# A change to a kernel

A Trainium2 kernel in raw Bass. Each change is traced through the code before it is run; then its result is given, and at the end why.

## The inputs

From the reference program:

~~~python
kernel_name = 'mk_gnn_resnorm_d4_gnn_r32_ee6f84'
~~~

The reference program's inputs, by name, type and shape:

~~~text
x: float32 [2048, 64]
src: int32 [65536]
dst: int32 [65536]
edge_attr_16: float32 [65536, 16]
L0_gnn_Wq: float32 [64, 64]
L0_gnn_bq: float32 [64]
L0_gnn_Wk: float32 [64, 64]
L0_gnn_bk: float32 [64]
L0_gnn_Wv: float32 [64, 64]
L0_gnn_bv: float32 [64]
L0_gnn_Wo: float32 [64, 64]
L0_gnn_bo: float32 [64]
L0_gnn_pos_enc: float32 [125, 4, 16]
L1_gnn_W_l: float32 [64, 64]
L1_gnn_b_l: float32 [64]
L1_gnn_W_r: float32 [64, 64]
L1_gnn_b_r: float32 [64]
L1_gnn_W_e: float32 [64, 16]
L1_gnn_att: float32 [1, 8, 8]
L1_gnn_bias: float32 [64]
L1_gnn_gamma: float32 [64]
L1_gnn_beta: float32 [64]
L2_gnn_W1: float32 [128, 128]
L2_gnn_b1: float32 [128]
L2_gnn_W2: float32 [128, 64]
L2_gnn_b2: float32 [64]
L3_gnn_w_neigh: float32 [64, 64]
L3_gnn_w_self: float32 [64, 64]
L3_gnn_b_self: float32 [64]
~~~

## The kernel

This version passes the check below. Parts that the changes do not touch are left out, as marked.

~~~python
import concourse.bass as bass
from concourse import mybir
from contextlib import ExitStack
F32 = mybir.dt.float32
BF16 = mybir.dt.bfloat16
I32 = mybir.dt.int32
ALU = mybir.AluOpType
ACT = mybir.ActivationFunctionType
AX = mybir.AxisListType
N = 2048
E = 65536
C = 64
P = 128
NB = N // P
G = 4
EC = G * P
NCH = E // EC
NQ = NCH + NB
NT = NQ + 2
KVOL = 125
NI = -(-N // KVOL)
H0, D0 = 4, 16
H1, D1 = 8, 8
ED = 16
HID = 128
NG = P // H1
KG = NQ * G // NG
# ... lines 28 to 33 stand in the diff
def build(nc, io, out):
    ctx = ExitStack()
    with ctx:
        def sb(name, shape, dt=F32):
            return ctx.enter_context(nc.sbuf_tensor(name, shape, dt))
        sems = {}
        def S(name):
# ... lines 41 to 50 stand in the diff
        zeros = sb("zeros", [1, 512])
        col_i = sb("col_i", [P, NT], I32)
        col_f = sb("col_f", [P, NT])
        part_i = sb("part_i", [P, 1], I32)
        part_f = sb("part_f", [P, 1])
# ... lines 56 to 64 left out
        w1a = sb("w1a", [C, HID])
        w1b = sb("w1b", [C + 1, HID])
        w2 = sb("w2", [HID, C])
        web = sb("web", [G * ED, G, C])
        pos = sb("pos", [KVOL, C])
# ... lines 70 to 73 left out
        sq = sb("sq", [P, NB * HID])
        st1 = sb("st1", [P, NB])
        st2 = sb("st2", [P, NB])
        st3 = sb("st3", [P, NB])
# ... lines 78 to 108 stand in the diff
        wgt = sb("wgt", [P, G * C])
        attn = sb("attn", [P, G * H0])
        atr = [sb(f"atr{s}", [P, G * ED]) for s in range(GS)]
        atT = [sb(f"atT{s}", [G * ED, P]) for s in range(SLOTS)]
        lg = sb("lg", [P, NQ * G * H1])
        lgT = sb("lgT", [P, TL])
# ... lines 115 to 130 stand in the diff
            if isinstance(m, int) and m < 0:
                return
            eng.wait_ge(S(name), m + 1)
        def steps(eng, body):
            for s in range(GS):
                body(s, s, 0)
            with eng.Fori(1, NQ // GS) as i:
                for s in range(GS):
                    body(i * GS + s, s, i)
        def counted(eng):
            seen = {}
            def wait_next(name):
                seen[name] = seen.get(name, 0) + 1
                eng.wait_ge(S(name), seen[name])
# ... lines 145 to 147 left out
        def _(sp):
            wait_next = counted(sp)
            def load(dst, src, name):
                sp.dma_start(dst, src).then_inc(S(name), 16)
            load(dst_i[:, :], io["dst"].rearrange("(c e) -> c e", e=EC), "dst_in")
            load(src_i[:, :], io["src"].rearrange("(c e) -> c e", e=EC), "src_in")
            load(x[:, :, :], io["x"].rearrange("(b p) c -> p b c", p=P), "x_in")
            weights = [
# ... lines 156 to 158 left out
                (wo[:, :], io["L0_gnn_Wo"]), (pos[:, :], io["L0_gnn_pos_enc"].rearrange("k h d -> k (h d)")),
                (wraw[:, 0:C], io["L1_gnn_W_l"]), (wraw[:, C:2 * C], io["L1_gnn_W_r"]),
                (wraw[:, 2 * C:3 * C], io["L3_gnn_w_neigh"]), (wraw[:, 3 * C:4 * C], io["L3_gnn_w_self"]),
                (split(weraw[:, :], ED), io["L1_gnn_W_e"][:, None, :].to_broadcast([C, G, ED])), (wlr[C:C + 1, 0:C], io["L1_gnn_b_l"][None, :]),
# ... lines 163 to 166 left out
            spread = [io["L0_gnn_bo"], io["L1_gnn_att"].rearrange("a h c -> (a h c)"), io["L1_gnn_bias"],
                      io["L1_gnn_gamma"], io["L1_gnn_beta"], io["L2_gnn_b2"]]
            weights += [(vecs[:, i, :], v[None, :].to_broadcast([P, C])) for i, v in enumerate(spread)]
# ... lines 170 to 180 stand in the diff
            attrs = io["edge_attr_16"].rearrange("(c j p) k -> p c j k", j=G, p=P)
            def attr(q, s, i):
                c = sp.value_load(ctab[0:1, bass.ds(q, 1)], min_val=0, max_val=NCH - 1)
                done(sp, "l1_tr", q - GS)
                load(atr[s].ap().rearrange("p (o j k) -> p o j k", o=1, j=G), attrs[:, bass.ds(c, 1), :, :],
# ... lines 186 to 195 stand in the diff
            def respill(q, s, i):
                done(sp, "l1b_pay", q - GS)
                load(g64[s], spill_dram[:, bass.ds(q, 1), :].rearrange("p o c -> p (o c)"), f"l1b_rows{s}")
# ... lines 199 to 210 stand in the diff
            wait_next = counted(pool)
            pool.iota(col_i[:, :], pattern=[[1, NT]], base=0, channel_multiplier=0).then_inc(S("iota"), 1)
            pool.iota(part_i[:, :], pattern=[[0, 1]], base=0, channel_multiplier=1).then_inc(S("iota"), 1)
            pool.memset(ident[:, :], 0.0).then_inc(S("pool_set"), 1)
            pool.memset(gmask[:, :], 1.0).then_inc(S("pool_set"), 1)
            pool.wait_ge(S("pool_set"), 2)
            pool.affine_select(out=ident[:, :], in_=ident[:, :], compare_op=ALU.not_equal, fill=1.0, base=0,
                               pattern=[[-1, P]], channel_multiplier=1).then_inc(S("ident"), 1)
            pool.affine_select(out=gmask[:, :], in_=gmask[:, :], compare_op=ALU.is_ge, fill=0.0, base=0,
                               pattern=[[-ED, G]], channel_multiplier=1).then_inc(S("pool_set"), 1)
            pool.wait_ge(S("pool_set"), 3)
            pool.affine_select(out=gmask[:, :], in_=gmask[:, :], compare_op=ALU.is_ge, fill=0.0, base=ED - 1,
                               pattern=[[ED, G]], channel_multiplier=-1).then_inc(S("gmask"), 1)
            def gather(layer, table, dst, used):
                def turn(t):
                    for u in range(2):
                        for r in range(IXQ):
                            q = (2 * t + u) * IXQ + r
                            s = r % GS
                            if r == 0:
                                pool.wait_ge(S(f"{layer}_idx"), 2 * t + u + 1)
                            if r == IXQ - 1:
                                if not (isinstance(t, int) and u == 0):
                                    for z in range(GS):
                                        pool.wait_ge(S(f"{layer}_rows{z}"), (2 * t + u) * (16 * G * IXQ // GS))
                                pool.tensor_copy(idx[1 - u][:, :],
                                                 srcI[:, bass.ds(((2 * t + u) + 1) * IXQ * G, IXQ * G)]) \
                                    .then_inc(S(f"{layer}_idx"), 1)
                            done(pool, used, q - GS)
                            if layer == "l1" and not (isinstance(t, int) and u == 0):
                                pool.wait_ge(S(f"l1_spill{s}"), (2 * t + u) * 16)
                            pool.nop(nofuse=True)
                            for j in range(G):
                                pool.indirect_dma_start(dst(s, j), None, table[:, :],
# ... lines 245 to 251 stand in the diff
                turn(0)
                with pool.Fori(1, NQ // (2 * IXQ)) as t:
                    turn(t)
            def wide(s, j):
                return gat[s][:, j, :]
# ... lines 257 to 264 stand in the diff
            gather("l2", a_dram, wide, "l2_z")
            pool.wait_ge(S("x3_out"), 16)
            gather("l3", x3_dram, slim, "l3_sum")
        @block.tensor
        def _(pe):
            wait_next = counted(pe)
            def transpose_nodes(src, width, made):
                for b in range(NB):
                    last = pe.transpose(top[0:width, b * P:(b + 1) * P], src(b), ident[:, :])
                last.then_inc(S(made), 1)
            def project(dst, lhs, weight, width, name=None, start=True, stop=True):
                for b in range(NB):
                    last = pe.matmul(dst(b), lhs[:, b * P:(b + 1) * P], weight, start=start, stop=stop,
                                     skip_group_check=True)
                if name:
                    last.then_inc(S(name), 1)
            def zero_sums():
                wait_next("sums_free")
# ... lines 283 to 294 stand in the diff
                b = block_of(q)
# ... lines 296 to 304 stand in the diff
                wait_rows()
                done(pe, f"{layer}_oh", q)
                for j in range(G):
                    last = pe.matmul(acc[:, bass.ds(b * P, width)], oh[s % SLOTS][:, j, :], rhs(s, j),
# ... lines 309 to 315 stand in the diff
                    last = pe.matmul(ps[:, r * G + j, 0:NT], ids[:, j * P:(j + 1) * P], selF[:, :],
# ... lines 317 to 322 stand in the diff
            for k in range(4):
                pe.transpose(ps[0:C, 0, k * C:(k + 1) * C], wraw[:, k * C:(k + 1) * C], ident[0:C, 0:C])
            pe.matmul(ps[0:G * ED, 1, 0:C], weraw[:, :], ident[0:C, 0:C],
                      start=True, stop=True).then_inc(S("wt_ps"), 1)
            transpose_nodes(lambda b: x[:, b, :], C, "xT_ps")
            wait_next("wt_made")
# ... lines 329 to 345 stand in the diff
            transpose_nodes(lambda b: h[:, b, :], C, "aggT_ps")
            wait_next("aggT_made")
            project(lambda b: acc[:, b * C:(b + 1) * C], aggT[0:C, :], wo[:, :], C, "proj_ps")
            wait_next("x_made")
            transpose_nodes(lambda b: x[:, b, :], C, "xT_ps")
            wait_next("xT_made")
            project(lambda b: acc[:, b * P:(b + 1) * P], xT, wlr[:, :], P, "proj_ps")
            def take1(q, s, i):
                pe.wait_ge(S(f"l1_attr{s}"), i * 16 + 16)
                done(pe, "l1_z", q - SLOTS)
                pe.nop(nofuse=True)
                pe.transpose(ga[s % SLOTS][0:G * ED, 2 * P:3 * P], atr[s][:, :], ident[:, :]).then_inc(S("l1_tr"), 1)
                b = block_of(q)
                done(pe, "l1_atT", q)
                pe.matmul(ga[s % SLOTS][:, 0:G * C], atT[s % SLOTS][:, :], web[:, :, :].rearrange("p j c -> p (j c)"),
# ... lines 361 to 375 stand in the diff
            bank = 0
            for by_tile in (brk, run):
                for k in range(0, KG, 4):
                    done(pe, "bank_out", bank - 8)
                    for j in range(4):
                        last = pe.transpose(ps[:, bank % 8, j * P:(j + 1) * P], by_tile[:, (k + j) * P:(k + j + 1) * P],
                                            ident[:, :])
# ... lines 383 to 386 left out
            for k in range(4):
                last = pe.matmul(ps[0:1, k, 0:P], ends[:, k:k + 1], ident[:, :], start=True, stop=True)
# ... lines 389 to 394 left out
            for n, k in enumerate(range(0, KG, 4)):
                done(pe, "ex_out", n - 8)
                for j in range(4):
                    last = pe.transpose(ps[:, n % 8, j * P:(j + 1) * P], lgT[:, (k + j) * P:(k + j + 1) * P],
                                        ident[:, :])
# ... lines 400 to 402 left out
            def step1b(q, s, i):
                sum_rows("l1b", q, s, lambda s, j: pay[s % SLOTS][:, j, 0:C + H1], C + H1, lambda: done(pe, "l1b_pay", q))
            steps(pe, step1b)
            wait_next("x_made")
            transpose_nodes(lambda b: x[:, b, :], C, "xT_ps")
            wait_next("xT_made")
# ... lines 409 to 418 stand in the diff
            wait_next("agg_made")
            transpose_nodes(lambda b: rows[:, b * P:(b + 1) * P], HID, "aggT_ps")
# ... lines 421 to 425 left out
            def step3(q, s, i):
                sum_rows("l3", q, s, lambda s, j: g64[s][:, j * C:(j + 1) * C], C,
                         lambda: pe.wait_ge(S(f"l3_rows{s}"), i * 16 * G + 16 * G))
            steps(pe, step3)
# ... lines 430 to 433 left out
            for b in range(NB):
                pe.matmul(acc[:, b * C:(b + 1) * C], aggT[0:C, b * P:(b + 1) * P], wns[0:C, 0:C],
                          start=True, stop=False, skip_group_check=True)
                last = pe.matmul(acc[:, b * C:(b + 1) * C], xT[:, b * P:(b + 1) * P], wns[:, C:2 * C],
                                 start=False, stop=True, skip_group_check=True)
            last.then_inc(S("proj_ps"), 1)
        @block.scalar
        def _(act):
            wait_next = counted(act)
            def copy_banks(dst, width, ready, made):
                wait_next(ready)
                for k in range(4):
                    last = act.activation(dst[0:width, k * 512:(k + 1) * 512], ps[0:width, 4 + k, :], ACT.Copy)
                last.then_inc(S(made), 1)
            def root(dst, src):
                wait_next("square_sum")
                act.activation(dst, src, ACT.Sqrt).then_inc(S("root"), 1)
            copy_banks(xT, C, "xT_ps", "xT_made")
# ... lines 452 to 457 stand in the diff
            def attrs(q, s, i):
                done(act, "l1_tr", q)
                done(act, "l1_ga", q - SLOTS)
                act.activation(atT[s % SLOTS][:, :], ga[s % SLOTS][0:G * ED, 2 * P:3 * P], ACT.Copy).then_inc(S("l1_atT"), 1)
            steps(act, attrs)
            attrs(NQ, 0, NQ // GS)
            bank = 0
            for dst in (keyT, lgT):
                for k in range(0, KG, 4):
                    done(act, "bank_in", bank)
                    act.activation(dst[:, k * P:(k + 4) * P], ps[:, bank % 8, :], ACT.Copy) \
# ... lines 469 to 471 left out
            act.activation(lgT[:, :], lgT[:, :], ACT.Exp).then_inc(S("ex_made"), 1)
            for n, k in enumerate(range(0, KG, 4)):
# ... lines 474 to 491 left out
        def _(v):
            wait_next = counted(v)
            chain = [0]
            def link(ins):
                chain[0] += 1
                ins.then_inc(S("vector_chain"), 1)
                v.wait_ge(S("vector_chain"), chain[0])
            def over(vec, k):
                return vec[:, k:k + 1, :].to_broadcast([P, NB, C])
            def per_row(t, width=C):
                return t[:, :, None].to_broadcast([P, NB, width])
            v.memset(ones[:, :], 1.0)
# ... lines 504 to 506 left out
            v.memset(pay[0][:, :, C:C + 1], 1.0)
            v.memset(pay[1][:, :, C:C + 1], 1.0)
            v.wait_ge(S("iota"), 2)
            v.tensor_copy(col_f[:, :], col_i[:, :])
            link(v.tensor_copy(part_f[:, :], part_i[:, :]))
            link(v.tensor_single_scalar(notfirst[:, :], part_f[:, :], 0.0, op=ALU.is_gt))
            v.wait_ge(S("dst_in"), 16)
            link(v.tensor_single_scalar(blk[:, :], dst_i[:, 0:1], 7, op=ALU.arith_shift_right))
# ... lines 515 to 537 stand in the diff
                last = v.tensor_copy(split(dstK[:, :], G)[:, :, j], ps[:, G + j, 0:NT])
            link(last)
            link(v.tensor_tensor(split(dstL[:, :], G), split(dstK[:, :], G),
                                 bqb[:, :, None].to_broadcast([P, NT, G]), ALU.subtract))
            v.memset(srcI[:, NT * G:(NQ + IXQ) * G], 0)
            v.tensor_single_scalar(pen[:, :], dstL[:, :], 0.0, op=ALU.is_ge)
            link(v.tensor_single_scalar(prod[:, 0:0 + 512], dstL[:, 0:512], float(P), op=ALU.is_lt))
            link(v.tensor_tensor(pen[:, 0:512], pen[:, 0:512], prod[:, 0:512], ALU.mult))
            rest = NT * G - 512
# ... lines 547 to 552 stand in the diff
            v.wait_ge(S("gmask"), 1)
            for j in range(G):
                last = v.tensor_scalar(web[:, j, :], ps[0:G * ED, 1, 0:C], gmask[:, j:j + 1], None, ALU.mult)
            last.then_inc(S("wt_made"), 1)
            def normalise(dst, src, parts, heads):
                w = heads * D0
                link(v.tensor_tensor(sq[0:parts, 0:w], src, src, ALU.mult))
                link(v.reduce_sum(nrm[0:parts, 0:heads], split(sq[0:parts, 0:w], D0), AX.X))
# ... lines 561 to 564 left out
                link(v.tensor_tensor(split(dst, D0), split(src, D0),
                                     nrm[0:parts, 0:heads, None].to_broadcast([parts, heads, D0]), ALU.mult))
            wait_next("qkv_ps")
# ... lines 568 to 590 stand in the diff
                v.tensor_tensor(oh[s % SLOTS][:, :, :], col_f[:, None, 0:P].to_broadcast([P, G, P]),
# ... lines 592 to 611 stand in the diff
                link(v.tensor_single_scalar(st1[:, :], st1[:, :], 1.0 / C, op=ALU.mult))
                link(v.tensor_tensor(h[:, :, :], h[:, :, :], per_row(st1), ALU.subtract))
                link(v.tensor_tensor(split(sq[:, 0:NB * C], C), h[:, :, :], h[:, :, :], ALU.mult))
                link(v.reduce_sum(st2[:, :], split(sq[:, 0:NB * C], C), AX.X))
                v.tensor_scalar(st2[:, :], st2[:, :], 1.0 / C, 1e-5, ALU.mult, ALU.add).then_inc(S("square_sum"), 1)
                wait_next("root")
                link(v.reciprocal(st3[:, :], st2[:, :]))
                if gamma is None:
                    v.tensor_tensor(dst, h[:, :, :], per_row(st3), ALU.mult).then_inc(S("x_made"), 1)
                    return
                link(v.tensor_tensor(h[:, :, :], h[:, :, :], per_row(st3), ALU.mult))
                link(v.tensor_tensor(h[:, :, :], h[:, :, :], over(vecs, VGAMMA), ALU.mult))
                link(v.tensor_tensor(h[:, :, :], h[:, :, :], over(vecs, VBETA), ALU.add))
                link(v.tensor_single_scalar(h[:, :, :], h[:, :, :], 0.0, op=ALU.max))
            done(v, "l0_sum", NQ - 1)
            accb = split(acc, P)
            v.tensor_copy(cnt[:, :], accb[:, :, C])
            v.tensor_copy(h[:, :, :], accb[:, :, 0:C]).then_inc(S("agg_made"), 1)
# ... lines 630 to 633 left out
            link(v.tensor_tensor(h[:, :, :], split(acc[:, 0:NB * C], C), over(vecs, VBO), ALU.add))
            link(v.scalar_tensor_tensor(out=h[:, :, :], in0=x[:, :, :], scalar=2.0, in1=h[:, :, :],
                                        op0=ALU.mult, op1=ALU.add))
# ... lines 637 to 645 stand in the diff
                done(v, "l1_z", q)
                v.scalar_tensor_tensor(out=lky[:, :], in0=prod[:, 0:G * C], scalar=0.2, in1=prod[:, 0:G * C],
                                       op0=ALU.mult, op1=ALU.max).then_inc(S("l1_lky"), 1)
                done(v, "l1_lky", q)
                v.tensor_tensor(split(wgt[:, :], C), split(lky[:, :], C),
                                vecs[:, VATT:VATT + 1, :].to_broadcast([P, G, C]), ALU.mult) \
# ... lines 652 to 658 stand in the diff
                return t.rearrange("p (g k) -> p g k", g=NG)[:, :, :, None].to_broadcast([P, NG, KG, H1])
            def by_tile(t):
                return t.rearrange("p (k g h) -> p g k h", g=NG, h=H1)
            v.tensor_copy(by_tile(brk[:, 0:TL]), by_group(dstK[:, 0:NQ * G]))
            v.tensor_tensor(by_tile(run[:, :]), lg[:, :].rearrange("p (g k h) -> p g k h", g=NG, h=H1),
                            by_group(pen[:, 0:NQ * G]), ALU.add).then_inc(S("l1_logits"), 1)
            done(v, "bank_out", KG // 4 - 1)
            v.memset(brk[:, 0:1], 0.0)
            v.memset(brk[:, TL:TL + 1], 0.0)
            link(v.tensor_tensor(brk[:, 1:TL], keyT[:, 1:TL], keyT[:, 0:TL - 1], ALU.is_equal))
            link(v.tensor_scalar(brk[:, 1:TL], brk[:, 1:TL], -1.0, BIG, ALU.add, ALU.mult))
            done(v, "bank_out", 2 * KG // 4 - 1)
            def scan_right(src, initial):
                link(v.tensor_tensor_scan(out=run[:, :], data0=brk[:, 0:TL], data1=src, initial=initial,
                                          op0=ALU.add, op1=ALU.max))
            def scan_left(src, initial):
# ... lines 675 to 681 left out
            v.tensor_copy(ends[:, 1:2], run[:, 0:1]).then_inc(S("ends_made"), 1)
# ... lines 683 to 701 left out
            link(v.tensor_tensor_scan(out=crow[0:1, SAME, ::-1], data0=crow[0:1, T0, ::-1],
                                      data1=crow[0:1, T1, ::-1], initial=-BIG, op0=ALU.add, op1=ALU.max))
            for o, k in ((CR, WHOLE), (CL, SAME)):
                last = v.tensor_copy(crow[0:1, o, :].rearrange("p (g h) -> p h g", h=H1), row(k))
            last.then_inc(S("carry_made"), 1)
            wait_next("carry_ps")
            for k in range(2):
                last = v.tensor_copy(carry[:, k:k + 1], ps[:, 4 + k, 0:1])
            link(last)
            scan_right(lgT[:, :], carry[:, 0:1])
            link(v.tensor_copy(keyT[:, :], run[:, :]))
            scan_left(keyT[:, :], carry[:, 1:2])
            v.tensor_tensor(lgT[:, :], lgT[:, :], run[:, :], ALU.subtract).then_inc(S("shift_made"), 1)
            v.memset(sq[:, 0:1], 0.0).then_inc(S("sums_free"), 1)
            done(v, "ex_out", KG // 4 - 1)
            def step1b(q, s, i):
                onehot("l1b", q, s)
# ... lines 719 to 729 stand in the diff
            link(v.tensor_single_scalar(split(den, H1), accb[:, :, C:C + H1], 1e-16, op=ALU.add))
            link(v.reciprocal(den, den))
            v.tensor_copy(h[:, :, :], accb[:, :, 0:C])
            link(v.memset(sq[:, 0:1], 0.0))
            hh = h[:, :, :].rearrange("p b c -> p (b c)")
            link(v.tensor_tensor(split(hh, D1), split(hh, D1), den[:, :, None].to_broadcast([P, NB * H1, D1]),
                                 ALU.mult))
            link(v.tensor_tensor(h[:, :, :], h[:, :, :], over(vecs, VBIAS), ALU.add))
            link(v.tensor_tensor(h[:, :, :], h[:, :, :], x[:, :, :], ALU.add))
            norm(None, gamma=True)
            link(v.tensor_tensor(h[:, :, :], h[:, :, :], x[:, :, :], ALU.add))
# ... lines 741 to 755 stand in the diff
            v.tensor_copy(rows[:, 0:NB * HID], acc).then_inc(S("agg_made"), 1)
            link(v.tensor_tensor(h[:, :, :], over(vecs, VB2), per_row(cnt), ALU.mult))
            wait_next("proj_ps")
            link(v.tensor_tensor(h[:, :, :], h[:, :, :], split(acc[:, 0:NB * C], C), ALU.add))
            link(v.tensor_tensor(h[:, :, :], h[:, :, :], per_row(rdeg), ALU.mult))
            link(v.tensor_tensor(h[:, :, :], h[:, :, :], x[:, :, :], ALU.add))
            norm(x[:, :, :])
            v.memset(sq[:, 0:1], 0.0).then_inc(S("sums_free"), 1)
            def step3(q, s, i):
                onehot("l3", q, s)
            steps(v, step3)
            done(v, "l3_sum", NQ - 1)
            v.tensor_tensor(h[:, :, :], accb[:, :, 0:C], per_row(rdeg), ALU.mult).then_inc(S("agg_made"), 1)
            wait_next("proj_ps")
            v.wait_ge(S("x3_out"), 16)
# ... lines 771 to 791 left out
~~~

## The check

Each version is built for the chip and then run in the instruction-level simulator with its race detector on. The run must end, and the outputs must be finite and agree with the reference within bounds. A version can fail by a data race, a semaphore race, a deadlock, NaN or inf, wrong values, a read of memory that it has not written, or a refusal by the build. The simulator fills memory that was never written with NaN and refuses most reads of bytes that still belong to an earlier tile.

## Change 1, to the kernel above

~~~diff
--- before.py
+++ after.py
@@ -28,6 +28,7 @@
 TL = KG * P
 IXQ = 4
 NW = 26
+WHOLE_NUMBERS = 1.5 * 2 ** 23
 BIG = 1e30
 SLOTS = 2
 GS = 4
@@ -41,10 +42,10 @@
             if name not in sems:
                 sems[name] = ctx.enter_context(nc.semaphore(name))
             return sems[name]
-        kpv_dram = nc.dram_tensor("kpv_table", (N, 2 * C), F32, kind="Internal").ap()
         xl_dram = nc.dram_tensor("xl_table", (N, C), F32, kind="Internal").ap()
         a_dram = nc.dram_tensor("a_table", (N, HID), F32, kind="Internal").ap()
         x3_dram = nc.dram_tensor("x3_table", (N, C), F32, kind="Internal").ap()
+        ids_dram = nc.dram_tensor("step_ids", (NT, 3 * EC), BF16, kind="Internal").ap()
         spill_dram = nc.dram_tensor("xl_rows", (P, NQ, G * C), F32, kind="Internal").ap()
         ident = sb("ident", [P, P])
         ones = sb("ones", [P, P])
@@ -78,31 +79,31 @@
         nrm = sb("nrm", [P, NB * H1])
         xT = sb("xT", [C + 1, N])
         aggT = sb("aggT", [P, N])
-        tab = sb("tab", [P, NB * HID])
-        rows = sb("rows", [P, NI * HID])
+        tab3 = sb("tab3", [P, 3, NB * HID], BF16)
         cnt = sb("cnt", [P, NB])
         rdeg = sb("rdeg", [P, NB])
         kvn = sb("kvn", [NI, 2 * C])
+        kvn3 = sb("kvn3", [NI, 3, 2 * C], BF16)
+        pos3 = sb("pos3", [KVOL, 3, C], BF16)
         blk = sb("blk", [P, 1], I32)
         qc = sb("qc", [P, 2])
         cqb = sb("cqb", [P, NT])
         bqb = sb("bqb", [P, NT])
         selF = sb("selF", [P, NT])
-        sel = sb("sel", [P, NT], BF16)
-        dhi = sb("dhi", [P, EC], BF16)
-        dlo = sb("dlo", [P, EC], BF16)
+        begun = sb("begun", [P, NT])
+        qcol = sb("qcol", [P, 4])
         btab = sb("btab", [P, NT], I32)
         ctab = sb("ctab", [P, NT], I32)
-        nb = sb("nb", [P, NT])
         srcI = sb("srcI", [P, (NQ + IXQ) * G], I32)
         dstK = sb("dstK", [P, NT * G])
         dstL = sb("dstL", [P, NT * G])
         pen = sb("pen", [P, NT * G])
         idx = [sb(f"idx{s}", [P, IXQ * G], I32) for s in range(2)]
+        idb = [sb(f"idb{s}", [P, EC], BF16) for s in range(GS)]
         gat = [sb(f"gat{s}", [P, G, HID]) for s in range(GS)]
         g64 = [gat[s][:, 0:G // 2, :].rearrange("p j c -> p (j c)") for s in range(GS)]
         oh = [sb(f"oh{s}", [P, G, P]) for s in range(SLOTS)]
-        ohT = [sb(f"ohT{s}", [P, EC]) for s in range(SLOTS)]
+        ohT = [sb(f"ohT{s}", [P, 3 * EC], BF16) for s in range(SLOTS)]
         pay = [sb(f"pay{s}", [P, G, HID]) for s in range(SLOTS)]
         prod = sb("prod", [P, G * HID])
         lky = sb("lky", [P, G * C])
@@ -115,16 +116,21 @@
         keyT = sb("keyT", [P, TL])
         brk = sb("brk", [P, TL + 1])
         run = sb("run", [P, TL])
-        dst_i, src_i, tmp_i = (run[:, k * EC:(k + 1) * EC].bitcast(I32) for k in range(3))
-        dst_f, src_f = (keyT[:, k * EC:(k + 1) * EC] for k in range(2))
+        dst_i, src_i = (run[:, k * EC:(k + 1) * EC].bitcast(I32) for k in range(2))
+        dst_f, src_f, k_f, i_f = (keyT[:, k * EC:(k + 1) * EC] for k in range(4))
+        idrow = [lgT[:, k * 3 * EC // 2:(k + 1) * 3 * EC // 2].bitcast(BF16) for k in range(2)]
+        idb0 = [lgT[:, (2 + k) * 3 * EC // 2:(3 + k) * 3 * EC // 2].bitcast(BF16) for k in range(GS)]
+        tab = brk[:, 0:NB * HID]
+        rows = keyT[:, 0:NB * HID]
         ends = sb("ends", [P, 4])
         crow = sb("crow", [1, 12, P])
         carry = sb("carry", [P, 2])
         ps = ctx.enter_context(nc.psum_tensor("ps", [P, 8, 512], F32))
         acc = ps[:, 0:4, :].rearrange("p a b -> p (a b)")
         top = ps[:, 4:8, :].rearrange("p a b -> p (a b)")
-        bc = [ps[:, 4 + s, :] for s in range(SLOTS)]
+        kv = [ps[:, 4 + s, :] for s in range(SLOTS)]
         ga = [ps[:, 6 + s, :] for s in range(SLOTS)]
+        halves = ((0, P), (P, NT - P))
         def split(ap, width):
             return ap.rearrange("p (b c) -> p b c", c=width)
         def done(eng, name, m):
@@ -170,11 +176,15 @@
             assert len(weights) == NW
             for dst, src in weights:
                 load(dst, src, "w_in")
-            wait_next("kpv_made")
-            whole = N // KVOL
-            load(kpv_dram[0:whole * KVOL, :].rearrange("(i k) c -> k i c", k=KVOL),
-                 split(rows[0:KVOL, 0:whole * HID], HID), "kpv_out")
-            load(kpv_dram[whole * KVOL:N, :], rows[0:N - whole * KVOL, whole * HID:NI * HID], "kpv_out")
+            def bring_ids(layer, q, s, dst, width):
+                done(sp, f"{layer}_ohT", q - GS)
+                load(dst, ids_dram[bass.ds(q, 1), 0:width].to_broadcast([P, width]), f"{layer}_ids{s}")
+            wait_next("idrow_made")
+            load(ids_dram[0:P, :], idrow[0], "ids_out")
+            load(ids_dram[P:NT, :], idrow[1][0:NT - P, :], "ids_out")
+            sp.wait_ge(S("ids_out"), 32)
+            steps(sp, lambda q, s, i: bring_ids("l0", q, s, idb0[s], 3 * EC))
+            bring_ids("l0", NQ, 0, idb0[0], 3 * EC)
             wait_next("xl_made")
             load(xl_dram.rearrange("(b p) c -> p b c", p=P), split(rows[:, 0:NB * C], C), "xl_out")
             wait_next("steps_made")
@@ -186,10 +196,12 @@
                      f"l1_attr{s}")
             def attr_and_spill(q, s, i):
                 attr(q, s, i)
+                bring_ids("l1", q, s, idb[s][:, :], EC)
                 sp.wait_ge(S(f"l1_rows{s}"), i * 16 * G + 16 * G)
                 load(spill_dram[:, bass.ds(q, 1), :].rearrange("p o c -> p (o c)"), g64[s], f"l1_spill{s}")
             steps(sp, attr_and_spill)
             attr(NQ, 0, NQ // GS)
+            bring_ids("l1", NQ, 0, idb[0][:, :], EC)
             for s in range(GS):
                 sp.wait_ge(S(f"l1_spill{s}"), 16 * NQ // GS)
             wait_next("l1_logits")
@@ -199,12 +211,14 @@
             steps(sp, respill)
             wait_next("a_made")
             load(a_dram.rearrange("(b p) c -> p b c", p=P), split(rows[:, 0:NB * HID], HID), "a_out")
+            steps(sp, lambda q, s, i: bring_ids("l2", q, s, idb[s][:, :], EC))
+            bring_ids("l2", NQ, 0, idb[0][:, :], EC)
             for _ in range(3):
                 wait_next("x_made")
             load(x3_dram.rearrange("(b p) c -> p b c", p=P), x[:, :, :], "x3_out")
             wait_next("x_made")
             load(out.rearrange("(b p) c -> p b c", p=P), x[:, :, :], "result_out")
-            for name, n in (("result_out", 1), ("kpv_out", 2), ("xl_out", 1), ("a_out", 1), ("x3_out", 1)):
+            for name, n in (("result_out", 1), ("ids_out", 2), ("xl_out", 1), ("a_out", 1), ("x3_out", 1)):
                 sp.wait_ge(S(name), 16 * n)
         @block.gpsimd
         def _(pool):
@@ -245,7 +259,7 @@
                                                         bass.IndirectOffsetOnAxis(
                                                             idx[u][:, r * G + j:r * G + j + 1], 0)) \
                                     .then_inc(S(f"{layer}_rows{s}"), 16)
-                if layer != "l0":
+                if layer != "l1":
                     last = f"l{int(layer[1]) - 1}"
                     pool.wait_ge(S(f"{last}_idx"), NQ // IXQ + 1)
                 pool.tensor_copy(idx[0][:, :], srcI[:, 0:IXQ * G]).then_inc(S(f"{layer}_idx"), 1)
@@ -257,8 +271,6 @@
             def slim(s, j):
                 return g64[s][:, j * C:(j + 1) * C]
             wait_next("steps_made")
-            pool.wait_ge(S("kpv_out"), 32)
-            gather("l0", kpv_dram, wide, "l0_pay")
             pool.wait_ge(S("xl_out"), 16)
             gather("l1", xl_dram, slim, "l1_z")
             pool.wait_ge(S("a_out"), 16)
@@ -283,12 +295,6 @@
                 for k in range(4):
                     pe.matmul(ps[:, k, :], zeros[0:1, 0:P], zeros[0:1, :], start=True, stop=True,
                               skip_group_check=True)
-            def spread_targets(layer, q, s):
-                done(pe, f"{layer}_ohT", q - SLOTS)
-                for part in (dhi, dlo):
-                    last = pe.matmul(bc[s % SLOTS], sel[:, bass.ds(q, 1)].to_broadcast([P, P]), part[:, :],
-                                     start=part is dhi, stop=part is dlo)
-                last.then_inc(S(f"{layer}_bc"), 1)
             def block_of(q):
                 return pe.value_load(btab[0:1, bass.ds(q, 1)], min_val=0, max_val=NB - 1)
             def take_targets(layer, q, s, width, used):
@@ -296,9 +302,10 @@
                 done(pe, f"{layer}_ohT", q)
                 done(pe, used, q - SLOTS)
                 for j in range(G):
-                    last = pe.matmul(ga[s % SLOTS][:, j * width:(j + 1) * width],
-                                     ohT[s % SLOTS][:, j * P:(j + 1) * P],
-                                     tab[:, bass.ds(b * width, width)], start=True, stop=True)
+                    for part in range(3):
+                        last = pe.matmul(ga[s % SLOTS][:, j * width:(j + 1) * width],
+                                         ohT[s % SLOTS][:, j * P:(j + 1) * P],
+                                         tab3[:, part, bass.ds(b * width, width)], start=part == 0, stop=part == 2)
                 last.then_inc(S(f"{layer}_ga"), 1)
             def sum_rows(layer, q, s, rhs, width, wait_rows):
                 b = block_of(q)
@@ -309,7 +316,10 @@
                                      start=False, stop=True, skip_group_check=True)
                 last.then_inc(S(f"{layer}_sum"), 1)
             wait_next("begun_made")
-            pe.matmul(ps[:, 0, 0:NT], ones[:, :], selF[:, :], start=True, stop=True).then_inc(S("begun_ps"), 1)
+            pe.matmul(ps[:, 0, 0:NT], ones[:, :], begun[:, :], start=True, stop=True)
+            for k, (a, n) in enumerate(halves):
+                last = pe.matmul(ps[0:n, 1, k:k + 1], begun[:, a:a + n], ones[:, 0:1], start=True, stop=True)
+            last.then_inc(S("begun_ps"), 1)
             wait_next("sel_made")
             for r, ids in enumerate((src_f, dst_f)):
                 for j in range(G):
@@ -317,6 +327,11 @@
                                      start=True, stop=True)
             last.then_inc(S("ids_ps"), 1)
             wait_next("steps_made")
+            for k, (a, n) in enumerate(halves):
+                for r, ids in enumerate((dst_f, k_f, i_f)):
+                    last = pe.matmul(ps[0:n, 3 * k + r, :], selF[:, a:a + n], ids, start=True, stop=True)
+            last.then_inc(S("idrow_ps"), 1)
+            wait_next("idrow_made")
             wait_next("ident")
             pe.wait_ge(S("w_in"), 16 * NW)
             pe.wait_ge(S("x_in"), 16)
@@ -329,17 +344,25 @@
             wait_next("xT_made")
             project(lambda b: acc[:, b * C:(b + 1) * C], xT, wq[:, :], C)
             pe.matmul(ps[0:NI, 2, 0:2 * C], xT[:, 0:NI], wkv[:, :], start=True, stop=True).then_inc(S("qkv_ps"), 1)
-            wait_next("kvn_made")
-            for i in range(NI):
-                o = top[0:KVOL, i * HID:(i + 1) * HID] if i < NB else ps[0:KVOL, 3, 0:HID]
-                last = pe.matmul(o, ident[0:NI, i:i + 1].to_broadcast([NI, KVOL]), kvn[:, :], start=True, stop=True)
-            last.then_inc(S("kpv_ps"), 1)
+            wait_next("tables_made")
             zero_sums()
-            spread_targets("l0", 0, 0)
+            def take_sources(q, s):
+                done(pe, "l0_ohT", q)
+                done(pe, "l0_kv", q - SLOTS)
+                for j in range(G):
+                    o = kv[s % SLOTS][:, j * HID:(j + 1) * HID]
+                    for part in range(3):
+                        pe.matmul(o, ohT[s % SLOTS][0:NI, 2 * EC + j * P:2 * EC + (j + 1) * P], kvn3[:, part, :],
+                                  start=part == 0, stop=False, skip_group_check=True)
+                    for part in range(3):
+                        last = pe.matmul(o[:, 0:C], ohT[s % SLOTS][0:KVOL, EC + j * P:EC + (j + 1) * P],
+                                         pos3[:, part, :], start=False, stop=part == 2, skip_group_check=True)
+                last.then_inc(S("l0_src"), 1)
             take_targets("l0", 0, 0, C, "l0_prod")
+            take_sources(0, 0)
             def step0(q, s, i):
-                spread_targets("l0", q + 1, (s + 1) % GS)
                 take_targets("l0", q + 1, (s + 1) % GS, C, "l0_prod")
+                take_sources(q + 1, (s + 1) % GS)
                 sum_rows("l0", q, s, lambda s, j: pay[s % SLOTS][:, j, 0:C + 1], C + 1, lambda: done(pe, "l0_pay", q))
             steps(pe, step0)
             wait_next("agg_made")
@@ -361,15 +384,14 @@
                           start=True, stop=False, skip_group_check=True)
                 done(pe, "l1_ohT", q)
                 for j in range(G):
-                    last = pe.matmul(ga[s % SLOTS][:, j * C:(j + 1) * C], ohT[s % SLOTS][:, j * P:(j + 1) * P],
-                                     tab[:, bass.ds(b * C, C)], start=False, stop=j == G - 1,
-                                     skip_group_check=True)
+                    for part in range(3):
+                        last = pe.matmul(ga[s % SLOTS][:, j * C:(j + 1) * C],
+                                         ohT[s % SLOTS][:, j * P:(j + 1) * P], tab3[:, part, bass.ds(b * C, C)],
+                                         start=False, stop=j == G - 1 and part == 2, skip_group_check=True)
                 last.then_inc(S("l1_ga"), 1)
             def step1(q, s, i):
-                spread_targets("l1", q + 1, (s + 1) % GS)
                 take1(q + 1, (s + 1) % GS, i + (s + 1) // GS)
             wait_next("xr_made")
-            spread_targets("l1", 0, 0)
             take1(0, 0, 0)
             steps(pe, step1)
             wait_next("l1_logits")
@@ -409,10 +431,8 @@
             project(lambda b: acc[:, b * P:(b + 1) * P], xT[0:C, :], w1a[:, :], P)
             project(lambda b: top[:, b * P:(b + 1) * P], xT, w1b[:, :], P, "proj_ps")
             zero_sums()
-            spread_targets("l2", 0, 0)
             take_targets("l2", 0, 0, HID, "l2_z")
             def step2(q, s, i):
-                spread_targets("l2", q + 1, (s + 1) % GS)
                 take_targets("l2", q + 1, (s + 1) % GS, HID, "l2_z")
                 sum_rows("l2", q, s, lambda s, j: pay[s % SLOTS][:, j, :], HID, lambda: done(pe, "l2_relu", q))
             steps(pe, step2)
@@ -452,6 +472,13 @@
             root(nrm[:, 0:NB * H0], nrm[:, 0:NB * H0])
             root(nrm[0:NI, 0:H0], nrm[0:NI, 0:H0])
             root(nrm[0:KVOL, 0:H0], nrm[0:KVOL, 0:H0])
+            def keys_values(q, s, i):
+                done(act, "l0_src", q)
+                done(act, "l0_pay", q - GS)
+                act.activation(gat[s][:, :, :].rearrange("p j c -> p (j c)"), kv[s % SLOTS], ACT.Copy) \
+                    .then_inc(S("l0_kv"), 1)
+            steps(act, keys_values)
+            keys_values(NQ, 0, NQ // GS)
             copy_banks(aggT, C, "aggT_ps", "aggT_made")
             root(st2[:, :], st2[:, :])
             copy_banks(xT, C, "xT_ps", "xT_made")
@@ -515,23 +542,29 @@
             link(v.tensor_copy(qc[:, 0:1], blk[:, :]))
             link(v.scalar_tensor_tensor(out=qc[:, 1:2], in0=qc[:, 0:1], scalar=notfirst[:, 0:1],
                                         in1=part_f[:, :], op0=ALU.mult, op1=ALU.add))
-            v.tensor_scalar(selF[:, :], col_f[:, :], qc[:, 1:2], None, ALU.is_ge).then_inc(S("begun_made"), 1)
-            v.tensor_copy(dst_f[:, :], dst_i[:, :])
+            v.tensor_scalar(begun[:, :], col_f[:, :], qc[:, 1:2], None, ALU.is_ge).then_inc(S("begun_made"), 1)
+            v.tensor_copy(dst_f, dst_i)
             v.wait_ge(S("src_in"), 16)
-            v.tensor_copy(src_f[:, :], src_i[:, :])
+            link(v.tensor_copy(src_f, src_i))
+            link(v.tensor_scalar(i_f, src_f, 1.0 / KVOL, -(KVOL // 2) / KVOL, ALU.mult, ALU.add))
+            link(v.tensor_single_scalar(i_f, i_f, WHOLE_NUMBERS, op=ALU.add))
+            link(v.tensor_single_scalar(i_f, i_f, WHOLE_NUMBERS, op=ALU.subtract))
+            v.scalar_tensor_tensor(out=k_f, in0=i_f, scalar=-float(KVOL), in1=src_f, op0=ALU.mult, op1=ALU.add)
             wait_next("begun_ps")
             link(v.tensor_scalar(cqb[:, :], ps[:, 0, 0:NT], -1.0, None, ALU.add))
-            v.tensor_scalar(sel[:, :], cqb[:, :], part_f[:, 0:1], None, ALU.is_equal)
             v.tensor_scalar(selF[:, :], cqb[:, :], part_f[:, 0:1], None, ALU.is_equal).then_inc(S("sel_made"), 1)
             v.tensor_copy(ctab[:, :], cqb[:, :])
             link(v.tensor_tensor(bqb[:, :], col_f[:, :], cqb[:, :], ALU.subtract))
             v.tensor_scalar(btab[:, :], bqb[:, :], float(NB - 1), None, ALU.min)
             link(v.tensor_scalar(bqb[:, :], bqb[:, :], float(P), None, ALU.mult))
-            v.tensor_scalar(nb[:, :], bqb[:, :], part_f[:, 0:1], None, ALU.add)
-            link(v.tensor_scalar(tmp_i[:, :], dst_i[:, :], 7, 7, ALU.arith_shift_right, ALU.arith_shift_left))
-            link(v.tensor_copy(dhi[:, :], tmp_i[:, :]))
-            link(v.tensor_single_scalar(tmp_i[:, :], dst_i[:, :], P - 1, op=ALU.bitwise_and))
-            v.tensor_copy(dlo[:, :], tmp_i[:, :])
+            for k, (a, n) in enumerate(halves):
+                last = v.tensor_scalar(qcol[0:n, k:k + 1], part_f[0:n, :], float(a + 1), None, ALU.add)
+            link(last)
+            for k, (a, n) in enumerate(halves):
+                last = v.tensor_tensor(qcol[0:n, 2 + k:3 + k], qcol[0:n, k:k + 1], ps[0:n, 1, k:k + 1], ALU.subtract)
+            link(last)
+            link(v.tensor_scalar(qcol[:, 0:1], qcol[:, 2:3], float(P), None, ALU.mult))
+            link(v.tensor_scalar(qcol[0:NT - P, 1:2], qcol[0:NT - P, 3:4], float(P), None, ALU.mult))
             wait_next("ids_ps")
             for j in range(G):
                 v.tensor_copy(split(srcI[:, 0:NT * G], G)[:, :, j], ps[:, j, 0:NT])
@@ -547,6 +580,14 @@
             link(v.tensor_single_scalar(prod[:, 0:rest], dstL[:, 512:NT * G], float(P), op=ALU.is_lt))
             link(v.tensor_tensor(pen[:, 512:NT * G], pen[:, 512:NT * G], prod[:, 0:rest], ALU.mult))
             v.tensor_scalar(pen[:, :], pen[:, :], -1.0, BIG, ALU.add, ALU.mult).then_inc(S("steps_made"), 1)
+            wait_next("idrow_ps")
+            for k, (a, n) in enumerate(halves):
+                link(v.tensor_scalar(dst_f[0:n, :], ps[0:n, 3 * k, :], qcol[0:n, k:k + 1], -1.0,
+                                     ALU.subtract, ALU.max))
+                v.tensor_single_scalar(idrow[k][0:n, 0:EC], dst_f[0:n, :], float(P), op=ALU.min)
+                v.tensor_copy(idrow[k][0:n, EC:2 * EC], ps[0:n, 3 * k + 1, :])
+                link(v.tensor_copy(idrow[k][0:n, 2 * EC:3 * EC], ps[0:n, 3 * k + 2, :]))
+            v.memset(sq[:, 0:1], 0.0).then_inc(S("idrow_made"), 2)
             wait_next("wt_ps")
             v.tensor_copy(wlr[0:C, :], ps[0:C, 0, 0:2 * C])
             v.tensor_copy(wns[0:C, :], ps[0:C, 0, 2 * C:4 * C])
@@ -568,23 +609,25 @@
             hf = h[:, :, :].rearrange("p b c -> p (b c)")
             v.tensor_copy(kvn[:, :], ps[0:NI, 2, 0:2 * C])
             link(v.tensor_copy(hf, acc[:, 0:NB * C]))
+            def thirds(dst3, src, tmp):
+                link(v.tensor_copy(dst3(0), src))
+                link(v.tensor_tensor(tmp, src, dst3(0), ALU.subtract))
+                link(v.tensor_copy(dst3(1), tmp))
+                link(v.tensor_tensor(tmp, tmp, dst3(1), ALU.subtract))
+                link(v.tensor_copy(dst3(2), tmp))
             normalise(tab[:, 0:NB * C], hf, P, NB * H0)
+            thirds(lambda k: tab3[:, k, 0:NB * C], tab[:, 0:NB * C], sq[:, 0:NB * C])
             normalise(kvn[:, 0:C], kvn[:, 0:C], NI, H0)
-            v.tensor_copy(kvn[:, C:C + 1], kvn[:, C:C + 1]).then_inc(S("kvn_made"), 1)
+            thirds(lambda k: kvn3[:, k, :], kvn[:, :], sq[0:NI, 0:2 * C])
             normalise(pos[:, :], pos[:, :], KVOL, H0)
-            wait_next("kpv_ps")
-            posn = pos[:, None, :].to_broadcast([KVOL, NB, C])
-            v.tensor_tensor(split(rows[0:KVOL, 0:NB * HID], HID)[:, :, 0:C], split(top[0:KVOL, :], HID)[:, :, 0:C],
-                            posn, ALU.add)
-            v.tensor_copy(split(rows[0:KVOL, 0:NB * HID], HID)[:, :, C:HID], split(top[0:KVOL, :], HID)[:, :, C:HID])
-            v.tensor_tensor(rows[0:KVOL, NB * HID:NB * HID + C], ps[0:KVOL, 3, 0:C], pos[:, :], ALU.add)
-            link(v.tensor_copy(rows[0:KVOL, NB * HID + C:NI * HID], ps[0:KVOL, 3, C:HID]))
-            v.memset(sq[:, 0:1], 0.0).then_inc(S("kpv_made"), 1)
+            thirds(lambda k: pos3[:, k, :], pos[:, :], sq[0:KVOL, 0:C])
+            v.memset(sq[:, 0:1], 0.0).then_inc(S("tables_made"), 1)
             v.memset(sq[:, 1:2], 0.0).then_inc(S("sums_free"), 1)
-            def onehot_T(layer, q, s, used):
-                done(v, f"{layer}_bc", q)
-                done(v, used, q - SLOTS)
-                v.tensor_scalar(ohT[s % SLOTS][:, :], bc[s % SLOTS], nb[:, bass.ds(q, 1)], None, ALU.is_equal) \
+            def onehot_T(layer, q, s, i, used, ids, width=EC):
+                for name in used:
+                    done(v, name, q - SLOTS)
+                v.wait_ge(S(f"{layer}_ids{s}"), i * 16 + 16)
+                v.tensor_scalar(ohT[s % SLOTS][:, 0:width], ids, part_f[:, 0:1], None, ALU.is_equal) \
                     .then_inc(S(f"{layer}_ohT"), 1)
             def onehot(layer, q, s):
                 done(v, f"{layer}_sum", q - SLOTS)
@@ -592,20 +635,20 @@
                                 dstL[:, bass.ds(q * G, G)][:, :, None].to_broadcast([P, G, P]), ALU.is_equal) \
                     .then_inc(S(f"{layer}_oh"), 1)
             def step0(q, s, i):
-                onehot_T("l0", q + 1, (s + 1) % GS, "l0_ga")
+                onehot_T("l0", q + 1, (s + 1) % GS, i + (s + 1) // GS, ("l0_ga", "l0_src"), idb0[(s + 1) % GS], 3 * EC)
                 onehot("l0", q, s)
                 done(v, "l0_ga", q)
-                v.wait_ge(S(f"l0_rows{s}"), i * 16 * G + 16 * G)
+                done(v, "l0_kv", q)
                 v.tensor_tensor(split(prod[:, 0:G * C], C), split(ga[s % SLOTS][:, 0:G * C], C), gat[s][:, :, 0:C],
                                 ALU.mult).then_inc(S("l0_prod"), 1)
                 done(v, "l0_prod", q)
                 v.reduce_sum(attn[:, :], split(prod[:, 0:G * C], D0), AX.X).then_inc(S("l0_attn"), 1)
                 done(v, "l0_attn", q)
-                for j in range(G):
-                    last = v.tensor_tensor(split(pay[s % SLOTS][:, j, 0:C], D0), split(gat[s][:, j, C:2 * C], D0),
-                                           attn[:, j * H0:(j + 1) * H0, None].to_broadcast([P, H0, D0]), ALU.mult)
-                last.then_inc(S("l0_pay"), 1)
-            onehot_T("l0", 0, 0, "l0_ga")
+                v.tensor_tensor(pay[s % SLOTS][:, :, 0:C].rearrange("p j (h d) -> p j h d", d=D0),
+                                gat[s][:, :, C:2 * C].rearrange("p j (h d) -> p j h d", d=D0),
+                                split(attn[:, :], H0)[:, :, :, None].to_broadcast([P, G, H0, D0]), ALU.mult) \
+                    .then_inc(S("l0_pay"), 1)
+            onehot_T("l0", 0, 0, 0, ("l0_ga", "l0_src"), idb0[0], 3 * EC)
             steps(v, step0)
             def norm(dst, gamma=None):
                 link(v.reduce_sum(st1[:, :], h[:, :, :], AX.X))
@@ -637,9 +680,11 @@
             norm(x[:, :, :])
             wait_next("proj_ps")
             v.tensor_copy(split(rows[:, 0:NB * C], C), accb[:, :, 0:C]).then_inc(S("xl_made"), 1)
-            v.tensor_copy(split(tab[:, 0:NB * C], C), accb[:, :, C:P]).then_inc(S("xr_made"), 1)
+            link(v.tensor_copy(split(tab[:, 0:NB * C], C), accb[:, :, C:P]))
+            thirds(lambda k: tab3[:, k, 0:NB * C], tab[:, 0:NB * C], sq[:, 0:NB * C])
+            v.memset(sq[:, 0:1], 0.0).then_inc(S("xr_made"), 1)
             def step1(q, s, i):
-                onehot_T("l1", q + 1, (s + 1) % GS, "l1_ga")
+                onehot_T("l1", q + 1, (s + 1) % GS, i + (s + 1) // GS, ("l1_ga",), idb[(s + 1) % GS][:, :])
                 done(v, "l1_ga", q)
                 v.wait_ge(S(f"l1_rows{s}"), i * 16 * G + 16 * G)
                 v.tensor_tensor(prod[:, 0:G * C], ga[s % SLOTS][:, 0:G * C], g64[s], ALU.add).then_inc(S("l1_z"), 1)
@@ -652,7 +697,7 @@
                     .then_inc(S("l1_wgt"), 1)
                 done(v, "l1_wgt", q)
                 v.reduce_sum(lg[:, bass.ds(q * G * H1, G * H1)], split(wgt[:, :], D1), AX.X).then_inc(S("l1_lg"), 1)
-            onehot_T("l1", 0, 0, "l1_ga")
+            onehot_T("l1", 0, 0, 0, ("l1_ga",), idb[0][:, :])
             steps(v, step1)
             done(v, "l1_lg", NQ - 1)
             def by_group(t):
@@ -719,11 +764,10 @@
                 ex = lg[:, bass.ds(q * G * H1, G * H1)]
                 v.tensor_copy(pay[s % SLOTS][:, :, C:C + H1], split(ex, H1))
                 v.wait_ge(S(f"l1b_rows{s}"), i * 16 + 16)
-                for j in range(G):
-                    last = v.tensor_tensor(split(pay[s % SLOTS][:, j, 0:C], D1), split(g64[s][:, j * C:(j + 1) * C], D1),
-                                           lg[:, bass.ds(q * G * H1 + j * H1, H1)][:, :, None]
-                                           .to_broadcast([P, H1, D1]), ALU.mult)
-                last.then_inc(S("l1b_pay"), 1)
+                v.tensor_tensor(pay[s % SLOTS][:, :, 0:C].rearrange("p j (h d) -> p j h d", d=D1),
+                                g64[s].rearrange("p (j h d) -> p j h d", j=G, d=D1),
+                                split(ex, H1)[:, :, :, None].to_broadcast([P, G, H1, D1]), ALU.mult) \
+                    .then_inc(S("l1b_pay"), 1)
             steps(v, step1b)
             done(v, "l1b_sum", NQ - 1)
             den = sq[:, NB * C:NB * C + NB * H1]
@@ -741,15 +785,17 @@
             norm(x[:, :, :])
             wait_next("proj_ps")
             v.tensor_copy(rows[:, 0:NB * HID], acc).then_inc(S("a_made"), 1)
-            v.tensor_copy(tab[:, :], top).then_inc(S("sums_free"), 1)
+            link(v.tensor_copy(tab, top))
+            thirds(lambda k: tab3[:, k, :], tab, sq[:, :])
+            v.memset(sq[:, 0:1], 0.0).then_inc(S("sums_free"), 1)
             def step2(q, s, i):
-                onehot_T("l2", q + 1, (s + 1) % GS, "l2_ga")
+                onehot_T("l2", q + 1, (s + 1) % GS, i + (s + 1) // GS, ("l2_ga",), idb[(s + 1) % GS][:, :])
                 onehot("l2", q, s)
                 done(v, "l2_ga", q)
                 v.wait_ge(S(f"l2_rows{s}"), i * 16 * G + 16 * G)
                 v.tensor_tensor(pay[s % SLOTS][:, :, :], split(ga[s % SLOTS], HID), gat[s][:, :, :], ALU.add) \
                     .then_inc(S("l2_z"), 1)
-            onehot_T("l2", 0, 0, "l2_ga")
+            onehot_T("l2", 0, 0, 0, ("l2_ga",), idb[0][:, :])
             steps(v, step2)
             done(v, "l2_sum", NQ - 1)
             v.wait_ge(S("a_out"), 16)
~~~

### Trace

1. The diff, hunk by hunk.
- Constants: `WHOLE_NUMBERS` is added.
- DRAM: `kpv_dram` goes and `ids_dram` (NT x 3*EC, BF16) arrives.
- SBUF: `tab3`, `kvn3`, `pos3`, `begun`, `qcol` and `idb` are new. `tab`, `rows`, `sel`, `dhi`, `dlo` and `nb` go, and `ohT` becomes BF16 with 3*EC columns.
- Aliases: `k_f`, `i_f`, `rows` in `keyT`; `tab` in `brk`; `idrow`, `idb0` in `lgT`; `kv` is PSUM banks 4 and 5.
- Sync queue: `bring_ids`, the `ids_out` stores, the layer id loads.
- Pool: the l0 gather goes, and its predecessor wait now skips l1.
- PE: `spread_targets` goes. Three-part matmuls, a count of `begun` into bank 1, `idrow_ps` and `take_sources` are added.
- Scalar: `keys_values`.
- Vector: `begun`, `i_f`/`k_f`, `qcol`, `idrow`, `thirds`, `onehot_T` from ids, merged payload multiplies.

2. Sizes. NCH = 128, NB = 16, NQ = 144, NT = 146, KG = 144*4/16 = 36, TL = 4608. `idrow` and `idb0` take six pieces of 3*512/2 = 768 fp32 columns, so 6*768 = 4608 = TL, an exact fit. `k_f` and `i_f` end at column 2048 of `keyT`. `tab` and `rows` take 2048 of 4609 and 4608. Removed bytes per partition: 8192 + 8704 + 292 + 1024 + 1024 + 584 = 19820. Added: 12288 + 768 + 384 + 584 + 16 + 4096, plus 2048 for `ohT`, = 20184. Growth is 364 bytes, too small to pursue.

3. The source split. `i_f` is src/125 - 62/125, rounded by adding and subtracting 1.5*2^23. For src = 124 this gives 0.496, rounded to 0; for src = 125 it gives 0.504, rounded to 1. `k_f = src - 125*i_f` lies in 0..124, and `i_f` reaches 16, within NI = 17. All are whole numbers below 256 and exact in BF16. Each step is linked; closed.

4. The `begun` count. Vector writes `begun` and increments `begun_made`. PE then writes `ps[:, 0, 0:NT]` and, for k = 0 and 1, `ps[0:n, 1, k:k + 1]` with n = 128 and 18. The shapes fit: `begun[:, a:a + n]` stationary, `ones[:, 0:1]` moving, output [n, 1]. The last matmul increments `begun_ps`, and TensorE completes matmuls in program order, so both banks are ready at that wait. The value for step q is cqb + 1, so `qcol` column 2+k is (q + 1) - (cqb + 1), which is the block number, and times 128 the block base. Arithmetic closed.

5. Does anything hold bank 1 until Vector has read it? After `wait_next("begun_ps")` Vector runs, in order:
- `link(v.tensor_scalar(cqb[:, :], ps[:, 0, 0:NT], ...))`, which reads bank 0 and is waited for;
- `v.tensor_scalar(selF[:, :], ...).then_inc(S("sel_made"), 1)`;
- `ctab`, `bqb` (linked), `btab`, `bqb` (linked), then two `qcol` writes (linked);
- only then `v.tensor_tensor(qcol[0:n, 2 + k:3 + k], qcol[0:n, k:k + 1], ps[0:n, 1, k:k + 1], ALU.subtract)`.
So bank 1 is read after `sel_made` has risen, behind three further linked waits.

6. What PE does at that moment. It runs `wait_next("sel_made")`, then for r = 0, 1 and j = 0..3 `last = pe.matmul(ps[:, r * G + j, 0:NT], ids[:, j * P:(j + 1) * P], selF[:, :], ...)`. First trip r = 0, j = 0 writes bank 0, whose reader `cqb` was linked before `selF` was issued. Second trip r = 0, j = 1 writes bank 1, columns 0 to 145, on all 128 partitions. Columns 0 and 1 are exactly the two that Vector has still to read. The last trip, r = 1, j = 3, writes bank 7.

7. Might another wait order these? PE has none between `sel_made` and the eight matmuls. Its operands are `src_f`, `dst_f` and `selF`, all written before `sel_made`. Vector's next wait on PE is `wait_next("ids_ps")`, after the `qcol` reads; it holds later Vector instructions only. Nothing makes Vector's read precede the PE write. Before the change, bank 1 held nothing for Vector to read at this point, so the early `sel_made` was enough. Here it releases PE too early.

8. Consequence. The read and the write touch the same bytes of bank 1 with no order. The Trainium skill's PSUM page also says a TensorE write and a VectorE read in one bank and quadrant at once raise a collision. If PE wins, `qcol` takes an edge's source id in place of a count, and the block bases would be wrong as well. The race detector needs only the missing order, present on every schedule.

9. `idrow`. PE waits on `steps_made`, after Vector has copied banks 0 to 7 out, then writes banks 0 to 2 and 3 to 5. Vector reads `ps[0:n, 3 * k + r, :]` after `idrow_ps`, and its rewrite of `dst_f` follows PE's reads. `idrow_made` goes up by 2 while SP and PE each wait for 1; one instruction supplies both counts, so one increment meets either wait. Closed.

10. Id loads. SP waits for `ids_out` >= 32, both stores in full, before reading `ids_dram`. `bring_ids` waits on `ohT` of step q - 4 before refilling slot s, so each `ids{s}` semaphore has one load in flight. `onehot_T` for q = 0 waits for 16, for q = 4 for 32, and for q = 144 for 37*16, which the final load supplies. Closed.

11. `take_sources`. For j = 0..3, three `kvn3` matmuls then three `pos3` matmuls go to `o`. A later j's start clears the bank's bits only after the earlier group is complete, and data stays. Rows 0:NI and 0:KVOL of `ohT` match `kvn3` and `pos3`. `keys_values` waits for `l0_src` q, and PE waits for `l0_kv` q - 2 before reusing the bank. `gat[s]` waits for `l0_pay` q - 4. Closed.

12. `thirds` links every step, and its three parts are all written before `tables_made`, `xr_made` and `sums_free`. In l2 `top` is copied out and linked before `sums_free`. No fault there.

13. Weighing. The build has no visible reason to refuse, and the id, key/value and split paths hold. The bank 1 read of steps 5 to 7 is unordered with the second `ids_ps` matmul on every schedule, early in the kernel, ahead of any output comparison. The forecast is a data race in PSUM; wrong block bases would be a secondary symptom.

Verdict before the run: it fails with a data race (chance of passing: 3 in 100).

### Result

The version failed with a data race.

~~~text
PsumBankConflict: PSUM bank conflict (core 0): DVE READ(ps) and the earlier PE WRITE(ps) both use PSUM bank 1, partitions 0-31, and nothing orders them: the earlier instruction is PE instruction #5 and engine DVE is only synchronized with PE instructions through #3.
Prior Instruction I-1400 :  PE Matmult out=[dt.float32@ps_set+512:[[4096, 128], [1, 146]]] in=[dt.float32@selF_set:[[146, 128], [1, 146]], dt.float32@keyT_set+640:[[4608, 128], [1, 128]]] start_tensor_calc=True stop_tensor_calc=True tile_size=(128, 128) tile_position=(0, 0) 
Current Instruction I-4353 : DVE TensorTensor wait:S[vector_chain]>=13 out=[dt.float32@qcol_set+2:[[4, 128], [1, 1]]] in=[dt.float32@qcol_set:[[4, 128], [1, 1]], dt.float32@ps_set+512:[[4096, 128], [1, 1]]] op=AluOpType.subtract 
~~~

## Trying a fix

Steps 5 to 7 found it: I-1400 is the r = 0, j = 1 matmul, I-4353 the `qcol` subtract. The repair tried here raises `sel_made` after both bank 1 reads. The same slip recurs: `keys_values(NQ, 0, ...)` reads bank 4, but PE transposes there without awaiting that `l0_kv`.

~~~diff
--- before.py
+++ after.py
@@ -366,4 +366,5 @@
                 sum_rows("l0", q, s, lambda s, j: pay[s % SLOTS][:, j, 0:C + 1], C + 1, lambda: done(pe, "l0_pay", q))
             steps(pe, step0)
+            done(pe, "l0_kv", NQ)
             wait_next("agg_made")
             transpose_nodes(lambda b: h[:, b, :], C, "aggT_ps")
@@ -553,5 +554,4 @@
             wait_next("begun_ps")
             link(v.tensor_scalar(cqb[:, :], ps[:, 0, 0:NT], -1.0, None, ALU.add))
-            v.tensor_scalar(selF[:, :], cqb[:, :], part_f[:, 0:1], None, ALU.is_equal).then_inc(S("sel_made"), 1)
             v.tensor_copy(ctab[:, :], cqb[:, :])
             link(v.tensor_tensor(bqb[:, :], col_f[:, :], cqb[:, :], ALU.subtract))
@@ -564,4 +564,5 @@
                 last = v.tensor_tensor(qcol[0:n, 2 + k:3 + k], qcol[0:n, k:k + 1], ps[0:n, 1, k:k + 1], ALU.subtract)
             link(last)
+            v.tensor_scalar(selF[:, :], cqb[:, :], part_f[:, 0:1], None, ALU.is_equal).then_inc(S("sel_made"), 1)
             link(v.tensor_scalar(qcol[:, 0:1], qcol[:, 2:3], float(P), None, ALU.mult))
             link(v.tensor_scalar(qcol[0:NT - P, 1:2], qcol[0:NT - P, 3:4], float(P), None, ALU.mult))
~~~

`selF` now follows the linked `qcol` reads, so `sel_made` covers them; only PE uses `selF`, and `cqb` stays unchanged. The added PE wait asks for `l0_kv` 145, which Scalar's 145 calls supply: the last needs `l0_src` 145 and `l0_pay` 141, both raised without that wait. No space changes. The remaining risk is another hidden order fault in the aliased buffers or the long id path, which outweighs any risk of deadlock. Chance of passing: 82 in 100.

The patched version passed the check.

The run confirms that the reported conflict is gone and that none shows behind it. It does not prove the `l0_kv` hunk needed, as no run tested it alone, and the patched version was not run on a chip. The patch cures the fault. It gives up the overlap of the `ids_ps` matmuls with Vector's `ctab`, `bqb`, `btab` and first `qcol` work. A separate wait before the r = 0, j = 1 matmul would serve too.

## Why change 1 failed

The deciding rule, from the PSUM page of the Trainium skill, is that two engines' accesses to one bank and quadrant need an order. Before the change the only count was in bank 0, and its read was linked before `sel_made`.

The same rule asks for the wait on `l0_kv`, although no run reported that read.

A run on a chip could be harmed: an overlap in time raises `PSUM_COLLISION` and can give wrong data.

The trace in hindsight. The forecast was right. Steps 5 to 7 decided it: the bank, the r = 0, j = 1 matmul and the late Vector read all match the message.

Step 11 is false where it says "PE waits for `l0_kv` q - 2 before reusing the bank". That holds inside `take_sources`. After `steps(pe, step0)`, `transpose_nodes` writes `top`, which includes bank 4, behind `agg_made` only. Vector has then waited for `l0_kv` up to q = 143, while `keys_values(NQ, 0, NQ // GS)` reads bank 4 for q = 144. The printed failing code leaves that read unordered too; it comes later, and no run reported it. The patched version closes it with `done(pe, "l0_kv", NQ)` after `steps(pe, step0)`. For the same reason step 13 is false where it says that the key/value path holds.

Step 3 is false where it says that each step is linked: the `k_f` write is not. Its order does hold, since PE reads `k_f` only after `steps_made`, which a later Vector instruction raises.

The 364 bytes of step 2 and the 37*16 of step 10 recount correctly.

To carry over. When a change adds a PSUM result that another engine reads, find the waits that stand before the next access to that bank and quadrant by a different engine, and check that at least one of them can be met only after the new read is complete. For a loop that runs one step ahead, check the last trip's reader against the first writer after the loop.
